# A change to a kernel

A Trainium2 kernel in raw Bass for eight cores. Each change is traced through the code before it is run; then its result is given, and at the end why.

## The inputs

From the reference program:

~~~python
kernel_name = 'mk_decoder_preln_d2_seqx_r8_c76c82'
~~~

The reference program's inputs, by name, type and shape, before any split over the cores:

~~~text
x: float32 [4, 256, 256]
ctx_512: float32 [4, 1601, 64]
L0_attn_W_qkvz: float32 [256, 12288]
L0_attn_W_ba: float32 [256, 64]
L0_attn_conv_w: float32 [8192, 4]
L0_attn_dt_bias: float32 [32]
L0_attn_A_log: float32 [32]
L0_attn_norm_weight: float32 [128]
L0_attn_W_out: float32 [4096, 256]
L0_xattn_Wq: float32 [2048, 256]
L0_xattn_w_kc_q: float32 [16, 128, 192]
L0_xattn_w_kc_kv: float32 [16, 128, 64]
L0_xattn_W_qr: float32 [16, 192, 64]
L0_xattn_W_kr: float32 [16, 64, 64]
L0_xattn_Wo: float32 [256, 2048]
L0_ffn_w_gate: float32 [1024, 256]
L0_ffn_w_up: float32 [1024, 256]
L0_ffn_w_down: float32 [256, 1024]
L1_attn_Wq: float32 [256, 256]
L1_attn_Wk: float32 [64, 256]
L1_attn_Wv: float32 [64, 256]
L1_attn_Wp: float32 [256, 256]
L1_xattn_Wq: float32 [256, 256]
L1_xattn_Wkv_expand: float32 [512, 64]
L1_xattn_Wout: float32 [256, 256]
L1_ffn_gate_weight: float32 [64, 256]
L1_ffn_w_gate: float32 [64, 256, 96]
L1_ffn_w_up: float32 [64, 256, 96]
L1_ffn_w_down: float32 [64, 96, 256]
~~~

## The kernel

This version passes the check below. Parts that the changes do not touch are left out, as marked.

~~~python
import math
from contextlib import ExitStack
import concourse.bass as bass
import concourse.mybir as mybir
F32, BF16 = mybir.dt.float32, mybir.dt.bfloat16
ALU = mybir.AluOpType
ACT = mybir.ActivationFunctionType
AX_X = mybir.AxisListType.X
P = 128
CORES = 8
B, SEQ, D = 4, 256, 256
KD = D // P
# ... lines 13 to 17 left out
class Shared:
# ... lines 19 to 25 left out
        self.bank = ctx.enter_context(nc.psum_tensor("bank", [P, 8, BANK], F32))
    def sb(self, name, shape):
        return self.ctx.enter_context(self.nc.sbuf_tensor(name, shape, F32))
    def sem(self, name):
        self.sems.append(self.nc.alloc_semaphore(name=name))
        return self.sems[-1]
# ... lines 32 to 50 left out
def layer_norm(nc, m, tag, tiles, fetch=None):
# ... lines 52 to 54 left out
    with ExitStack() as tmp:
        def sb(name, shape):
            return tmp.enter_context(nc.sbuf_tensor(f"{tag}_{name}", shape, F32))
# ... lines 58 to 60 left out
        with nc.Block() as block:
# ... lines 62 to 92 left out
            def _(act):
                for j, t in enumerate(tiles):
                    act.wait_ge(s_tr, j + 1)
                    nc.scalar.activation(m.xnT[:, :, P * t:P * t + P],
                                         m.bank[:, t, 0:KD * P].rearrange("p (k n) -> p k n", k=KD),
                                         ACT.Copy).then_inc(s_copied, 1)
                act.wait_ge(s_copied, n)
SLOTS_RING = 4
AT_S = SLOTS_RING * 2304
# ... lines 102 to 110 left out
class Norms:
    def __init__(self, nc, m):
# ... lines 113 to 115 left out
        self.s_stat, self.s_mv, self.s_eps, self.s_rstd, self.s_xn, self.s_tr, self.s_done = (
            nc.alloc_semaphore(name=f"norm_{n}") for n in ("stat", "mv", "eps", "rstd", "xn", "tr", "done"))
# ... lines 118 to 121 left out
class LayerNorm:
# ... lines 123 to 149 left out
    def copy(self, act, t):
        act.wait_ge(self.n.s_tr, self.count[t])
        self.nc.scalar.activation(self.m.xnT[:, :, P * t:P * t + P],
                                  self.m.bank[:, self.banks[t], 0:KD * P].rearrange("p (k n) -> p k n", k=KD),
                                  ACT.Copy).then_inc(self.n.s_done, 1)
    def wait(self, eng, t):
        eng.wait_ge(self.n.s_done, self.count[t])
class Room:
    def __init__(self, nc, ctx, cols):
        self.t, self.cols = ctx.enter_context(nc.sbuf_tensor("room", [P, cols], F32)), cols
    def part(self, at, *dims):
        size = 1
        for n in dims:
            size *= n
        assert at + size <= self.cols
        flat = self.t[:, at:at + size]
        names = "abcd"[:len(dims)]
        return flat.rearrange(f"p ({' '.join(names)}) -> p {' '.join(names)}", **dict(zip(names, dims)))
HK, GR, HW = 16, 2, P
HV = HK * GR
TAPS = 4
J = 4
# ... lines 172 to 175 left out
POOL = {"w": KD * J * QKV, "raw": (2 + GR) * J * (TAPS - 1 + SEQ), "ct0": (2 + GR) * J * SEQ, "z0": NT * GR * HW,
        "wz": KD * J * ZW}
class Pool:
    def __init__(self, m):
        self.t = m.sb("pool", [P, sum(POOL.values())])
    def part(self, name):
        names = list(POOL)
        at = sum(POOL[n] for n in names[:names.index(name)])
        return self.t[:, at:at + POOL[name]]
class DeltaGates:
    ROWS = ROUNDS * GR * C * J
    def __init__(self, nc, m, ctx, d, gates):
# ... lines 188 to 190 left out
        def sb(name, shape, dt=F32):
            return ctx.enter_context(nc.sbuf_tensor(f"dg_{name}", shape, dt))
# ... lines 193 to 198 left out
        self.parts = sb("parts", [self.ROWS, 3, P], BF16)
# ... lines 200 to 227 left out
    def vector(self, dve):
# ... lines 229 to 265 left out
        v.tensor_tensor(self.rest[:, 0], self.turned, self.parts[:, 0], ALU.subtract).then_inc(s["r1"], 1)
        dve.wait_ge(s["r1"], 1)
        v.tensor_copy(self.parts[:, 1], self.rest[:, 0]).then_inc(s["p1"], 1)
        dve.wait_ge(s["p1"], 1)
        v.tensor_tensor(self.parts[:, 2], self.rest[:, 0], self.parts[:, 1], ALU.subtract).then_inc(s["r2"], 1)
# ... lines 271 to 275 left out
    def scalar(self, act):
# ... lines 277 to 290 left out
        a.activation(self.parts[:, 0], self.turned, ACT.Copy).then_inc(s["p0"], 1)
class Count:
    def __init__(self, sem, names):
        self.sem, self.n = sem, len(names)
# ... lines 295 to 298 left out
    def after(self, e, name):
        return e * self.n + self.index[name] + 1 + 2 * self.n
def delta_attention(nc, m, norm, d, pool, fold, norms):
    s_w, s_wz = m.sem("dn_w"), m.sem("dn_wz")
    s_wqk, s_cst, s_cw = m.sem("dn_w_qk"), m.sem("dn_cst"), [m.sem(f"dn_cw{s}") for s in range(2)]
    with ExitStack() as tmp:
        def sb(name, shape):
            return tmp.enter_context(nc.sbuf_tensor(f"dn_{name}", shape, F32))
# ... lines 307 to 312 left out
        def fetch_weights(sp):
# ... lines 314 to 316 left out
            sp.dma_start(w[:, :, :, 2 * HW:QKV], d["dn_w"][0, :, :, :, 2 * HW:QKV]).then_inc(s_w, 16)
# ... lines 318 to 320 left out
def delta_rounds(nc, m, d, gates, first_gates, w, wz, cw, constants, s_w, s_wqk, s_wz, s_cw, s_cst, pool, fold, norms):
    GS = [(h, c) for h in range(GR) for c in range(C)]
    SG = [(h, c) for c in range(C) for h in range(GR)]
    TOP = 6
# ... lines 325 to 327 left out
    NCH = len(CH)
# ... lines 329 to 331 left out
    PJ = [("p", ch, hf) for ch in CH for hf in range(2)]
    FRONT += [("v", g) for g in range(4)] + [("n", c) for c in range(C)] + PJ[:2] + [("pad", 0)] + PJ[2:4]
    FILL = dict(zip(range(1, TOP), PJ[4:] + [("z", 0)]))
# ... lines 335 to 342 left out
    ZJ = [("z", q) for q in range(4)]
    SUMS = [("sr",), ("ss",)] + [("a", g) for g in range(4)]
# ... lines 345 to 348 left out
    FOLD_A = dict(enumerate([PJ[0], PJ[2]] + [FILL[l] for l in range(1, TOP)] + [("z", 1)]))
    FOLD_B = dict(enumerate([PJ[3]] + [("pad", l) for l in range(1, TOP)] + [("z", 2), ("sr",), ("z", 3)], 1))
    assert list(FOLD_A) == list(range(fold.PAIRS)) and list(FOLD_B) == list(range(1, fold.STEPS))
    FOLD_READ = {job: (fold.read_a, i + 1) for i, job in FOLD_A.items()}
    FOLD_READ.update((job, (fold.read_b, i)) for i, job in FOLD_B.items())
    EARLY = 2
    V_PROJ = [("conv", ch, i, j) for ch in CH for i in range(1, TAPS) for j in range(J)]
    A_PROJ = [("raw", ch, hf) for ch in CH for hf in range(2)]
# ... lines 357 to 362 left out
    V_AHEAD = ["ss"] + [("e", g) for g in range(4)]
# ... lines 364 to 375 left out
    G_AHEAD = ["r", "nk", "rq", "r2", "c2"] + [("ec", g) for g in range(4)]
# ... lines 377 to 380 left out
    pj, vj, aj = (Count(m.sem(f"dn_proj_{n}"), s) for n, s in (("pe", PJ + ZJ), ("dve", V_PROJ), ("act", A_PROJ)))
    qj = Count(m.sem("dn_sums_pe"), SUMS)
# ... lines 383 to 385 left out
    vh, ph = Count(m.sem("dn_ahead_dve"), V_AHEAD), Count(m.sem("dn_ahead_pool"), G_AHEAD)
# ... lines 387 to 390 left out
    LAST_CONV = V_PROJ[-1]
# ... lines 392 to 417 left out
    fold.bank_a = {i: bank_of(job) for i, job in FOLD_A.items()}
    fold.bank_b = {i: bank_of(job) for i, job in FOLD_B.items()}
# ... lines 420 to 429 left out
    def last_round(e):
        return e == ROUNDS - 1
    with ExitStack() as tmp:
        def sb(name, shape):
            return tmp.enter_context(nc.sbuf_tensor(f"dn_{name}", shape, F32))
        wo = sb("wo", [HW, J, GR, D])
        ones = sb("ones", [P, 32])
        rows = tmp.enter_context(nc.sbuf_tensor("dn_rows", [3, 4 * J * P], BF16))
# ... lines 438 to 440 left out
        raw = pool.part("raw").rearrange("p (c j t) -> p c j t", c=NCH, j=J)
# ... lines 442 to 464 left out
        S = sb("S", [HW, GR, J, HW])
# ... lines 466 to 485 left out
        with nc.Block() as block:
            @block.sync
            def _(sp):
# ... lines 489 to 491 left out
                for e in range(ROUNDS):
                    s = e % 2
                    if not first(e):
                        sp.wait_ge(vj.sem, vj.after(e - 2, LAST_CONV))
# ... lines 496 to 501 left out
                    sp.wait_ge(qj.sem, qj.after(e - 1, ("a", 3)))
                    for n in range(3):
                        sp.dma_start(rows[n:n + 1, :], first_gates.parts[4 * J * e:4 * J * e + 4 * J, n, :]).then_inc(s_rows, 16)
                    if not last_round(e):
                        sp.wait_ge(pj.sem, pj.after(e, PJ[-1]))
                        sp.dma_start(w, d["dn_w"][e + 1]).then_inc(s_w, 16)
                    else:
# ... lines 509 to 511 left out
                        sp.wait_ge(vj.sem, vj.after(e, LAST_CONV))
                        sp.wait_ge(qj.sem, qj.after(e, ("sr",)))
# ... lines 514 to 516 left out
                    sp.dma_start(wo[:], d["dn_wo"][e]).then_inc(s_wo, 16)
                for i in range(fold.SLOTS, fold.PAIRS):
                    sp.wait_ge(fold.s_b, i - 2)
                    fold.load(sp, i)
            @block.tensor
            def _(pe):
                pe.sem_inc(pj.sem, pj.credit())
                pe.sem_inc(qj.sem, qj.credit())
                pe.sem_inc(pm.sem, pm.credit())
                first_gates.tensor_logits(pe)
                def take(job, e, now):
                    n = RING.index(job)
                    if first(e) and job in PROJ:
                        return FIRST.get(job, n % 8)
                    k, r = n - 8, now
                    if k < 0:
                        k, r = k + len(RING), now - 1
                    while (RING[k] not in FOLD_READ if last_round(r) and RING[k] in PROJ else
                           RING[k][0] == "pad" and not (last_round(r) and RING[k] in FOLD_READ)):
                        k -= 8
                        if k < 0:
                            k, r = k + len(RING), r - 1
                    if last_round(r) and RING[k] in FOLD_READ:
                        pe.wait_ge(*FOLD_READ[RING[k]])
                    elif RING[k] in PROJ:
                        if RING[k][0] == "p":
                            pe.wait_ge(aj.sem, aj.after(r + 1, ("raw",) + RING[k][1:]))
                        elif RING[k][0] == "z":
                            pe.wait_ge(zj.sem, zj.after(r + 1, RING[k]))
                        elif RING[k][0] == "sr":
                            pe.wait_ge(gh.sem, gh.after(r + 1, ("sr",)))
                        elif RING[k][0] == "a":
                            pe.wait_ge(vh.sem, vh.after(r + 1, ("e", RING[k][1])))
                        else:
                            pe.wait_ge(vh.sem, vh.after(r + 1, "ss"))
                    else:
                        c_, step = reader(RING[k])
                        pe.wait_ge(c_.sem, c_.after(r, step))
                    return n % 8
                def gate_job(e, s, job):
                    if first(e):
                        for had in [p for p in PJ if FIRST[p] == FIRST[job]]:
                            pe.wait_ge(aj.sem, aj.after(0, ("raw",) + had[1:]))
# ... lines 560 to 578 left out
                def decay_rows(e, g):
# ... lines 580 to 587 left out
                    nc.tensor.matmul(m.bank[:, bank, :], ones3[:], rows[:, J * P * g:J * P * g + J * P],
                                     start=True, stop=True).then_inc(qj.sem, 1)
                def sum_rows(e):
# ... lines 591 to 595 left out
                    last.then_inc(qj.sem, 1)
                def sum_columns(e):
                    bank = take(("ss",), e, e - 1)
                    pe.wait_ge(gh.sem, gh.after(e, ("sr",)))
                    for i in range(4):
                        last = nc.tensor.transpose(m.bank[:, bank, P * i:P * i + P], srow[:, P * i:P * i + P], m.ident[:, 0, :])
                    last.then_inc(qj.sem, 1)
                def project(e, jobs):
                    if not first(e):
                        pe.wait_ge(s_w, e * 16 + 16)
                    for n, job in ((PJ.index(p), p) for p in jobs):
                        bank = take(job, e, e - 1)
                        if first(e):
                            pe.wait_ge(s_wqk if job[1] < 2 else s_w, 16)
# ... lines 610 to 612 left out
                            for had in [p for p in PJ[:n] if FIRST[p] == bank]:
                                pe.wait_ge(aj.sem, aj.after(0, ("raw",) + had[1:]))
# ... lines 615 to 625 left out
                def front(e, s):
# ... lines 627 to 634 left out
                    for c in range(C):
                        bank = take(("qk", c), e, e)
# ... lines 637 to 640 left out
                    bank = take(("k",), e, e)
# ... lines 642 to 644 left out
                    for g, (h, c) in enumerate(GS):
                        bank = take(("v", g), e, e)
# ... lines 647 to 649 left out
                                                       ct[s][:, 2 + h, j, P * c:P * c + P], m.ident[:, 0, :])
                        last.then_inc(pm.sem, 1)
                    for c in range(C):
                        bank = take(("n", c), e, e)
                        pe.wait_ge(vm.sem, vm.after(e, ("w0", c)))
                        nc.tensor.matmul(m.bank[:, bank, 0:2 * PR * 32], swap[:], w0[:, c].rearrange("p m n -> p (m n)"),
                                         start=True, stop=True).then_inc(pm.sem, 1)
                    if not last_round(e):
                        project(e + 1, PJ[:4])
                    else:
                        folded(0)
# ... lines 661 to 670 stand in the diff
                        return take(name, e, e)
                    def ahead(name):
                        if last_round(e):
                            return
                        if name[0] == "p":
                            project(e + 1, [name])
                        else:
                            gate_job(e + 1, 1 - s, name)
                    def two_banks(name):
                        first_bank = job(name + (0,))
                        assert job(name + (1,)) == first_bank + 1
# ... lines 682 to 816 left out
            def _(act):
# ... lines 818 to 838 left out
                def silu(e, s, ch):
                    act.wait_ge(vj.sem, vj.after(e, ("conv", ch, TAPS - 1, J - 1)))
# ... lines 841 to 845 left out
                def sums(e):
                    act.wait_ge(qj.sem, qj.after(e, ("sr",)))
                    nc.scalar.activation(srow, m.bank[:, bank_of(("sr",)), :], ACT.Copy).then_inc(gh.sem, 1)
                def raw_copy(e, ch, hf):
                    act.wait_ge(vj.sem, vj.after(e - 1, ("conv", ch, TAPS - 1, J - 1)))
                    act.wait_ge(pj.sem, pj.after(e, ("p", ch, hf)))
                    nc.scalar.activation(raw[:, ch, 2 * hf:2 * hf + 2, TAPS - 1:],
                                         m.bank[:, bank_in(e, ("p", ch, hf)), :].rearrange("p (j t) -> p j t", j=2),
                                         ACT.Copy).then_inc(aj.sem, 1)
                def first_tap(e, s, ch):
# ... lines 856 to 858 left out
                    act.wait_ge(aj.sem, aj.after(e, ("raw", ch, 1)))
# ... lines 860 to 870 left out
                def rest(e, s):
# ... lines 872 to 878 left out
                    def scaled_gates(tiles):
                        act.wait_ge(ph.sem, ph.after(e, "rq"))
# ... lines 881 to 890 left out
                    for l in range(TOP):
# ... lines 892 to 898 left out
                        for c in range(C):
                            src = pair_of(("y", l, c))
                            if l < TOP - 1:
                                nc.scalar.activation(Y[:, c], src, ACT.Copy).then_inc(am.sem, 1)
                            else:
                                nc.scalar.activation(Y[:, c, 1], src[:, 1], ACT.Copy).then_inc(am.sem, 1)
# ... lines 905 to 918 left out
                    for c in range(C):
                        src = pair_of(("x", TOP, c))
                        nc.scalar.activation(Yf[half(0), c, :, :, half(1)].rearrange("p m t n -> p t m n"), src[half(0)],
                                             ACT.Copy, scale=-1.0).then_inc(am.sem, 1)
                    if more:
                        silu(e + 1, 1 - s, 1)
                    for h in range(GR):
                        nc.scalar.activation(S[:, h], bank(("s", h)), ACT.Copy).then_inc(am.sem, 1)
# ... lines 927 to 961 left out
            def _(pool):
                t = nc.gpsimd
                t.memset(raw[:, :, :, 0:TAPS - 1], 0.0).then_inc(s_pad, 1)
# ... lines 965 to 971 left out
                pool.sem_inc(ph.sem, ph.credit())
                pool.wait_ge(s_cst, 48)
                def scaled_decays(e):
                    beta = gates[:, e, 0]
                    pool.wait_ge(vh.sem, vh.after(e, "ss"))
                    t.tensor_tensor(rr[:], ssv[:], m.neghalf[:].rearrange("p (a t) -> p a t", a=2), ALU.pow).then_inc(ph.sem, 1)
                    pool.wait_ge(ph.sem, ph.after(e, "r"))
                    pool.wait_ge(vm.sem, vm.after(e - 1, ("u1", GR - 1)))
                    t.tensor_tensor(nk[:], ssv[:, 1], rr[:, 1], ALU.mult).then_inc(ph.sem, 1)
                    t.tensor_scalar(rq[:], rr[:, 0], float(HW) ** -0.5, None, ALU.mult).then_inc(ph.sem, 1)
                    t.tensor_tensor(r2[:], rr[:, 1], rr[:, 1], ALU.mult).then_inc(ph.sem, 1)
                    pool.wait_ge(ph.sem, ph.after(e, "r2"))
                    t.tensor_tensor(c2[:], beta, r2[:].unsqueeze(2).to_broadcast([P, NT, GR]), ALU.mult).then_inc(ph.sem, 1)
                    pool.wait_ge(ph.sem, ph.after(e, "c2"))
                    for g, (h, c) in enumerate(SG):
                        pool.wait_ge(vh.sem, vh.after(e, ("e", g)))
# ... lines 988 to 993 stand in the diff
                    t.tensor_copy(x, eye.unsqueeze(1).to_broadcast([P, 2 * C * PR, N64])).then_inc(gm.sem, 1)
                def rest(e, s):
                    for h in range(GR):
                        pool.wait_ge(vm.sem, vm.after(e, ("ks", h)))
                        t.tensor_tensor(R[:, h], vp[:, h, 1::C, :], ks[:, h], ALU.subtract).then_inc(gm.sem, 1)
                    def rms(c, h):
                        pool.wait_ge(vm.sem, vm.after(e, ("ms", c, h)))
                        t.tensor_tensor(rx[:, h, c], ssx[:, h, c], m.neghalf[:, 0:4], ALU.pow).then_inc(gm.sem, 1)
                        pool.wait_ge(gm.sem, gm.after(e, ("rp", c, h)))
                        t.tensor_tensor(xn[:, 2 * h + c], xg[:, h, c::C, :], cols(rx[:, h, c]), ALU.mult).then_inc(gm.sem, 1)
# ... lines 1004 to 1011 left out
                    if not last_round(e):
# ... lines 1013 to 1017 left out
            def _(dve):
                t = nc.vector
                dve.sem_inc(vj.sem, vj.credit())
# ... lines 1021 to 1024 left out
                def tap(e, s, ch, i, heads):
                    if i == 1:
                        dve.wait_ge(tj.sem, tj.after(e, ("tap", ch)))
                    for j in heads:
                        if i > 1:
                            dve.wait_ge(vj.sem, vj.after(e, ("conv", ch, i - 1, j)))
                        t.scalar_tensor_tensor(out=ct[s][:, ch, j], in0=raw[:, ch, j, i:i + SEQ],
                                               scalar=cw[s][:, j, ch, i:i + 1], in1=ct[s][:, ch, j],
                                               op0=ALU.mult, op1=ALU.add).then_inc(vj.sem, 1)
# ... lines 1034 to 1043 left out
                def front(e, s):
# ... lines 1045 to 1048 left out
                    def triangle(c):
                        src = bank(("kk", c))
                        for h in range(GR):
                            dve.wait_ge(ph.sem, ph.after(e, ("ec", SG.index((h, c)))))
# ... lines 1053 to 1078 left out
                def norms(e):
                    n = bank_of(("ss",))
                    dve.wait_ge(qj.sem, qj.after(e, ("ss",)))
# ... lines 1082 to 1084 left out
                def decays(e, numbers):
                    dve.wait_ge(ph.sem, ph.after(e - 1, ("ec", 3)))
                    for g in numbers:
                        h, c = SG[g]
                        dve.wait_ge(qj.sem, qj.after(e, ("a", g)))
# ... lines 1090 to 1096 left out
                def rest(e, s):
# ... lines 1098 to 1162 left out
                    if not last_round(e):
                        norms(e + 1)
                    for n in range(4):
                        if n and not n % 2 and not last_round(e):
                            decays(e + 1, range(4))
                        tile = m.x[:, n // 2, :]
                        dve.wait_ge(pm.sem, pm.after(e, ("out", n)))
                        dve.wait_ge(vm.sem, vm.after(e, ("x+", n - 1)) if n % 2 else vm.after(e - 1, ("x+", n + 1)))
                        t.tensor_tensor(tile, m.bank[:, bank_of(("out", n)), 0:D], tile, ALU.add).then_inc(vm.sem, 1)
                        if last_round(e) and n % 2:
                            dve.wait_ge(vm.sem, vm.after(e, ("x+", n)))
                            nxt.statistics(dve, n // 2)
                            nxt.scale(dve, n // 2)
                rounds(dve, front, project, rest, gates_ahead)
L, LR, CQ, KW = 64, 64, 192, P
# ... lines 1178 to 1184 stand in the diff
    def __init__(self, nc, m, d, pool):
# ... lines 1186 to 1241 stand in the diff
        if i >= 2:
# ... lines 1243 to 1257 stand in the diff
                last = t.tensor_copy(self.wfold[:, i - 2, :, :, a, :], src)
        last.then_inc(self.read_b, 1)
def latent_attention(nc, m, d, pool, fold, room, nxt):
    LEN = CONTEXT
    LT = (LEN + P - 1) // P
    LAST = LEN - (LT - 1) * P
    UNITS = HEADS * C
    END_BANKS = (7, 2)
    PER = 2 * C
    Q4 = LEN // 4
# ... lines 1268 to 1280 left out
    at = 0
    parts = {}
    for name, dims in (("rot", (LEN,)), ("prob", (2, LEN)), ("q2", (HEADS, SEQ)), ("kv", (LT, L)), ("nh", (2, 2)), ("nm", (2,)),
                       ("ss", (2, 3)), ("tot", (2,)), ("rec", (2,)), ("turned", (4, (LEN + 1) // 2)), ("cT", (PAIRS, SEQ))):
        parts[name] = room.part(at, *dims)
# ... lines 1286 to 1298 left out
    def tensor(pe):
# ... lines 1300 to 1316 left out
        pe.wait_ge(s_qc, PAIRS)
        pe.wait_ge(s_kh, 2)
        pe.wait_ge(s_tk, 1)
        def scores(u):
            head, t = u // C, u % C
            for half in range(2):
                if u:
                    pe.wait_ge(s_ex, 3 * (u - 1) + (1 if half == 0 else 3))
                for c in (2 * half, 2 * half + 1):
                    rows, (at, width) = slice(L * (c % 2), L * (c % 2) + L), CHUNKS[c]
                    nc.tensor.matmul(m.bank[:, c, 0:width], q2[rows, head, P * t:P * t + P],
                                     rot[rows, at:at + width], start=True, stop=True).then_inc(s_sc, 1)
# ... lines 1329 to 1357 left out
        def context_of_tile(t, tiles):
            for lt in tiles:
                k = min(P, LEN - P * lt)
                for h in range(2):
                    at = SEQ * h + P * t
# ... lines 1363 to 1367 left out
        def outputs(pairs, tiles):
            for i in pairs:
                for t in tiles:
                    pe.wait_ge(s_ctc, i + 1 + (t if i == PAIRS - 1 else 0))
# ... lines 1372 to 1386 left out
        pe.wait_ge(s_pa, 2 * PER * PAIRS)
        pe.wait_ge(s_pd, 2 * PER * PAIRS)
        pe.wait_ge(s_ctc, PAIRS - 1)
# ... lines 1390 to 1395 left out
    def scalar(act):
        for n in range(PAIRS):
            if n == PAIRS // 2:
                act.wait_ge(s_kt, 1)
                nc.scalar.activation(rot[0:L, HALF:LEN], rot[L:2 * L, HALF:LEN], ACT.Copy).then_inc(s_kh, 1)
            act.wait_ge(s_q, n + 1)
            nc.scalar.activation(q2[:, 2 * n:2 * n + 2, :],
                                 m.bank[:, 4 + n % 2, :].rearrange("p (h n) -> p h n", h=2),
                                 ACT.Copy).then_inc(s_qc, 1)
        def copy(v, n):
            act.wait_ge(s_tr, 4 * v + n + 2)
            nc.scalar.activation(PT[:, v // PER % 2, 4 * n:4 * n + 4, P * (v % PER):P * (v % PER) + P],
                                 m.bank[:, 4 + (n + 1) % 3, :].rearrange("p (a t) -> p a t", a=4),
                                 ACT.Copy).then_inc(s_pa, 1)
        for u in range(UNITS + 1):
# ... lines 1411 to 1427 left out
            if u > PER and u % PER == 0:
                p = u // PER - 2
                act.wait_ge(s_pv, p + 1)
                nc.scalar.activation(cT[:, p, :], m.bank[:, 7, 0:SEQ], ACT.Copy).then_inc(s_ctc, 1)
        for t in range(C):
            act.wait_ge(s_pv, PAIRS + t)
            nc.scalar.activation(cT[:, PAIRS - 1, P * t:P * t + P], m.bank[:, END_BANKS[t], P * t:P * t + P],
                                 ACT.Copy).then_inc(s_ctc, 1)
        for t in range(C):
            nxt.copy(act, t)
    def vector(dve):
# ... lines 1439 to 1444 left out
        for rows, at in halves:
# ... lines 1446 to 1448 left out
        t.tensor_copy(rot[L:2 * L, 0:LEN - HALF], rot[0:L, 0:LEN - HALF]).then_inc(s_kh, 1)
# ... lines 1450 to 1453 left out
        nc.vector.tensor_copy(kv[0:LAST, LT - 1, 0:L],
                              m.bank[0:LAST, 7, L * (LT - 9):L * (LT - 8)]).then_inc(s_tk, 1)
        for u in range(UNITS + 1):
# ... lines 1457 to 1466 left out
            if u:
                v = u - 1
                at = slice(P * (v % PER), P * (v % PER) + P)
# ... lines 1470 to 1472 left out
                nc.vector.tensor_copy(PT[0:LAST, v // PER % 2, LT - 1, at], m.bank[0:LAST, 4, 0:P]).then_inc(s_pd, 1)
# ... lines 1474 to 1499 left out
class MlpWeights:
# ... lines 1501 to 1505 left out
    def load(self, eng):
        for dst, src in ((self.gate, "f0_gate"), (self.up, "f0_up"), (self.down, "f0_down")):
            eng.dma_start(dst[:], self.d[src]).then_inc(self.loaded, 16)
# ... lines 1509 to 1583 left out
G, GH, HD = 4, 4, 16
WIDE_HD = 32
class AttentionWeights:
# ... lines 1587 to 1591 left out
    def load(self, eng):
        for n, src in self.names.items():
            eng.dma_start(self.held[n][:], src).then_inc(self.loaded, 16)
class ContextKeys:
    def __init__(self, nc, ctx, weights):
# ... lines 1597 to 1600 left out
        self.zero, self.projected, self.copied = (nc.alloc_semaphore(name=f"ctx_{n}") for n in ("zero", "projected", "copied"))
    def project(self, nc, m, pe):
        W = self.weights.held
# ... lines 1604 to 1608 left out
    def project_values(self, nc, m, pe):
        W = self.weights.held
# ... lines 1611 to 1614 left out
    def copy_keys(self, nc, m, act):
        act.wait_ge(self.projected, 1)
        for half in range(2):
            nc.scalar.activation(self.kT[:, 2 * half:2 * half + 2, :],
                                 m.bank[:, half, :].rearrange("p (g t) -> p g t", g=2), ACT.Copy).then_inc(self.copied, 1)
    def copy_values(self, nc, m, act):
        act.wait_ge(self.zero, 1)
        act.wait_ge(self.projected, 2)
        nc.scalar.activation(self.V[:, :, :, 0:HD], m.bank[:, 5, :].rearrange("p (c h n) -> p c h n", c=C, n=HD),
                             ACT.Copy).then_inc(self.copied, 1)
def causal_attention(nc, m, tag, weights, mask, mask_loaded, context, keys_of, room, norm, nxt):
    SCALE = float(HD) ** -0.5
    W = weights.held
    wq, wk, wv, wo = W["wq"], W["wk"], W["wv"], W["wo"]
# ... lines 1629 to 1642 left out
    S = room.part(AT_S, G, GH, SEQ)
# ... lines 1644 to 1652 left out
    def score(g):
        first, at = GH * (g % 2), SEQ * (g // 2)
# ... lines 1655 to 1663 left out
    def zeros():
        nc.gpsimd.memset(V[:, :, :, HD:WIDE_HD], 0.0).then_inc(s_zero, 1)
        nc.gpsimd.memset(keys_of.V[:, :, :, HD:WIDE_HD], 0.0).then_inc(keys_of.zero, 1)
# ... lines 1667 to 1669 left out
    def gpsimd(pool):
        for g in range(G):
            pool.wait_ge(s_rc, g + 1)
            normalise(nc.gpsimd, g, slice(0, GH if g < G - 1 else GH // 2)).then_inc(s_pn, 1)
        nxt.power(pool, OWN)
    def tensor(pe):
# ... lines 1676 to 1695 left out
        def scores(g):
            for r in range(GH):
                rows = slice(32 * r, 32 * r + 32)
# ... lines 1699 to 1771 left out
    def scalar(act):
        if context:
            act.wait_ge(s_q, 1)
            nc.scalar.activation(qT, queries(0), ACT.Copy, scale=SCALE).then_inc(s_qs, 1)
        else:
            act.wait_ge(s_zero, 1)
            act.wait_ge(s_v, 1)
            nc.scalar.activation(V[:, :, :, 0:HD], m.bank[:, VALUES, 0:C * VH * HD].rearrange("p (c h n) -> p c h n", c=C, h=VH),
                                 ACT.Copy).then_inc(s_vc, 1)
# ... lines 1781 to 1787 left out
        def turned_copy(g):
# ... lines 1789 to 1791 left out
            nc.scalar.activation(PT[:, g % 2, 0], turned(g, 0), ACT.Copy).then_inc(s_pa, 1)
        def context_of(g):
            act.wait_ge(s_pv, g + 1)
            nc.scalar.activation(OT[:, g, :], m.bank[:, CONTEXTS[g], 0:P], ACT.Copy).then_inc(s_otc, 1)
# ... lines 1796 to 1802 left out
    def vector(dve):
# ... lines 1804 to 1848 left out
        normalise(nc.vector, G - 1, slice(GH // 2, GH)).then_inc(s_dn, 1)
# ... lines 1850 to 1856 left out
    return Programs(tensor, scalar, vector, gpsimd, zeros=zeros)
EXPERTS, TOP, EW = 64, 8, 96
# ... lines 1859 to 1861 left out
GW = EG * EW
HT = GW // P
UPS = KD * 2 * GW
STEP_COLS = UPS + HT * D
class ExpertWeights:
# ... lines 1867 to 1876 left out
    def load(self, eng, e):
        eng.dma_start(self.ring[e % self.slots], self.d["m1_w"][e]).then_inc(self.loaded[e % self.slots], 16)
    def load_first(self, eng):
        eng.dma_start(self.route[:], self.d["m1_route"]).then_inc(self.route_loaded, 16)
        for e in range(self.slots):
            self.load(eng, e)
    def wait(self, eng, e):
        eng.wait_ge(self.loaded[e % self.slots], 16 * (e // self.slots) + 16)
    def side(self, e, side, k):
        at = (2 * k + side) * GW
        return self.ring[e % self.slots][:, at:at + GW]
    def down(self, e, c):
        at = UPS + c * D
        return self.ring[e % self.slots][:, at:at + D]
def experts(nc, m, w, room, norm, out, s_out):
    s_gu, s_sg, s_wg, s_h, s_ht, s_htc, s_y, s_x = (
        m.sem(f"moe_{n}") for n in ("gu", "sg", "wg", "h", "ht", "htc", "y", "x"))
    s_lg, s_cp, s_mx, s_rep, s_sel, s_sub, s_exp, s_em, s_sum, s_rec, s_w = (
        m.sem(f"rt_{n}") for n in ("lg", "cp", "mx", "rep", "sel", "sub", "exp", "em", "sum", "rec", "w"))
    at = AT_S
    parts = {}
# ... lines 1898 to 1900 left out
        parts[name] = room.part(at, *dims)
# ... lines 1902 to 1951 left out
    def scalar(act):
        act.wait_ge(s_sub, 1)
        nc.scalar.activation(ex[:], ex[:], ACT.Exp).then_inc(s_exp, 1)
        for e in range(STEPS + 1):
# ... lines 1956 to 1961 left out
            if e:
# ... lines 1963 to 1966 left out
                nc.scalar.activation(hT[:, v % 2], m.bank[:, 4 + v % 2, 0:GW].rearrange("p (c t) -> p c t", c=HT),
                                     ACT.Copy).then_inc(s_htc, 1)
    def gpsimd(pool):
        pool.wait_ge(s_w, 1)
# ... lines 1971 to 1977 left out
    def vector(dve):
# ... lines 1979 to 1995 left out
        nc.vector.tensor_scalar(weight[:], em[:], rec[:], None, ALU.mult).then_inc(s_w, 1)
# ... lines 1997 to 2008 left out
        self.sync, self.finished, self.zeros = sync, finished, zeros
def program(nc, d, out):
    with ExitStack() as ctx:
# ... lines 2012 to 2015 left out
        fold = LatentFold(nc, m, d, pool)
# ... lines 2017 to 2079 left out
def kernel(**inputs):
# ... lines 2081 to 2085 left out
    arrays = {"ident4": np.tile(np.eye(P, dtype=np.float32), (1, 4))}
# ... lines 2087 to 2090 left out
    sides = [inputs[n].reshape(STEPS, EG, KD, P, EW).transpose(0, 3, 2, 1, 4).reshape(STEPS, P, KD, 1, GW)
             for n in ("L1_ffn_w_gate", "L1_ffn_w_up")]
    down = inputs["L1_ffn_w_down"].reshape(STEPS, HT, P, D).transpose(0, 2, 1, 3)
    arrays["m1_w"] = np.concatenate([np.concatenate(sides, 3).reshape(STEPS, P, UPS), down.reshape(STEPS, P, -1)], 2)
    def heads32(w, swap):
        w = w.reshape(G, GH, HD, -1)
        if swap:
            w = np.concatenate([w[:, :, HD // 2:], w[:, :, :HD // 2]], 2)
        wide = np.zeros((G, GH, 32, w.shape[3]), w.dtype)
        wide[:, :, :HD] = w
        return wide.reshape(G, P, -1).transpose(0, 2, 1)
    def versions(w):
        return np.stack([rows_first(heads32(w, s)) for s in (False, True)], 3)
    def tiles(w):
        return w.reshape(KD, P, w.shape[1]).transpose(1, 0, 2)
    arrays["a1_wq"] = versions(inputs["L1_attn_Wq"])
    arrays["a1_wk"] = versions(np.repeat(inputs["L1_attn_Wk"].reshape(G, 1, HD, D), GH, 1))
    def outputs32(w):
        wide = np.zeros((G, GH, WIDE_HD, D), w.dtype)
        wide[:, :, :HD] = w.T.reshape(G, GH, HD, D)
        return wide.reshape(G, P, D).transpose(1, 0, 2)
    arrays["a1_wv"], arrays["a1_wo"] = tiles(inputs["L1_attn_Wv"].T), outputs32(inputs["L1_attn_Wp"])
    arrays["x1_wq"] = rows_first(heads32(inputs["L1_xattn_Wq"], False))[:, :, :, None]
    arrays["x1_wk"] = heads32(inputs["L1_xattn_Wkv_expand"][:D], False).transpose(1, 0, 2)[:, :, None, None]
    arrays["x1_wv"] = inputs["L1_xattn_Wkv_expand"][D:].T[:, None]
    arrays["x1_wo"] = outputs32(inputs["L1_xattn_Wout"])
# ... lines 2117 to 2124 stand in the diff
    LEN = inputs["ctx_512"].shape[1]
    inv = (1.0 / np.float32(10000.0) ** (np.arange(0, L, 2, dtype=np.float32) / np.float32(L))).astype(np.float32)
    freqs = np.arange(LEN, dtype=np.float32)[:, None] * inv[None, :]
    sink = np.repeat(np.sin(freqs), 2, axis=-1)
    cosT = np.repeat(np.cos(freqs), 2, axis=-1).T
    sinT = np.concatenate([-sink[:, :L // 2], sink[:, L // 2:]], -1).T
    def both_halves(table):
        half = (LEN + 1) // 2
        return np.concatenate([table[:, :half], table[:, LEN - half:]], 0)
    w = inputs["L0_attn_W_qkvz"].reshape(KD, P, ROUNDS, J, QKV + ZW).transpose(2, 1, 0, 3, 4)
    arrays["dn_w"], arrays["dn_wz"] = w[..., :QKV], w[..., QKV:]
    wba = inputs["L0_attn_W_ba"].reshape(D, HK, 2, GR).transpose(0, 2, 1, 3).reshape(D, 2 * HV)
    arrays["dn_wba"] = tiles(wba)
    arrays["dn_dt"], arrays["dn_alog"] = inputs["L0_attn_dt_bias"], inputs["L0_attn_A_log"]
    cw = inputs["L0_attn_conv_w"].reshape(-1, HW, TAPS)
    cw = np.concatenate([cw[:HK, None], cw[HK:2 * HK, None], cw[2 * HK:].reshape(HK, GR, HW, TAPS)], 1)
    arrays["dn_cw"] = cw.reshape(ROUNDS, J, 2 + GR, HW, TAPS).transpose(0, 3, 1, 2, 4)
    arrays["dn_wo"] = inputs["L0_attn_W_out"].reshape(ROUNDS, J, GR, HW, D).transpose(0, 3, 1, 2, 4)
    arrays["dn_nw"] = inputs["L0_attn_norm_weight"].reshape(HW, 1)
    arrays["dn_upper"] = np.triu(np.ones((P, P), np.float32))
    row, col = np.arange(P)[:, None], np.arange(P)[None, :]
# ... lines 2146 to 2148 left out
    arrays["dn_masks"] = np.stack(masks + [row == col], 1).astype(np.float32)
    arrays["dn_swap"] = np.eye(P, dtype=np.float32)[np.arange(P) ^ 1]
# ... lines 2151 to 2155 left out
    for core in range(CORES):
# ... lines 2157 to 2178 left out
~~~

## The check

Each version is built for the chip and then run in the instruction-level simulator with its race detector on. The run must end, and the outputs must be finite and agree with the reference within bounds. A version can fail by a data race, a semaphore race, a deadlock, NaN or inf, wrong values, a read of memory that it has not written, or a refusal by the build. The simulator fills memory that was never written with NaN and refuses most reads of bytes that still belong to an earlier tile. The race detector takes semaphore waits and drains, with what follows from them, as order. Queue order serves between TensorE's matmuls and transposes, except in the row-tile case below; on another engine it does not order a compute instruction's write after an earlier compute instruction's read, whatever the distance. It also counts as data races, when nothing orders them, two engines on one PSUM bank and 32-partition quadrant, reads included; two matmuls from different row tiles of one tiling mode into one bank and quadrant; and two Pool instructions in which different Q7 cores both read or both write the same 16 partitions, the cores being counted from each operand's start partition. A wait on an engine's compute instruction covers its earlier compute instructions. Most reads of SBUF or PSUM bytes last written under another tensor's name are refused, padding included.

## Change 1, to the kernel above

~~~diff
--- before.py
+++ after.py
@@ -661,10 +661,7 @@
                         folded(1)
                 def folded(i):
                     e = ROUNDS - 1
-                    if i in FOLD_A:
-                        fold.first_products(pe, i, take(FOLD_A[i], e, e))
-                    if i in FOLD_B:
-                        fold.second_products(pe, i, take(FOLD_B[i], e, e))
+                    fold.products(pe, i, lambda: take(FOLD_A[i], e, e), lambda: take(FOLD_B[i], e, e))
                 def rest(e, s):
                     q, k = ct[s][:, 0], ct[s][:, 1]
                     def job(name):
@@ -988,6 +985,11 @@
                         at = 2 * h + c
                         t.tensor_tensor(Ec[:, at], E[:, at], cols(c2[:, c::C, h]), ALU.mult).then_inc(ph.sem, 1)
                 def front(e, s):
+                    if last_round(e):
+                        pool.wait_ge(vj.sem, vj.after(e, LAST_CONV))
+                        pool.wait_ge(qj.sem, qj.after(e, ("sr",)))
+                        pool.wait_ge(ph.sem, ph.after(e, ("ec", 3)))
+                        fold.zeros(pool)
                     pool.wait_ge(pm.sem, pm.after(e - 1, ("xt", 1, GR - 1)))
                     pool.wait_ge(pm.sem, pm.after(e - 1, ("out", 3)))
                     x = X.rearrange("p c m t n -> p (c m t) n")
@@ -1178,7 +1180,7 @@
 CONTEXT = 1601
 HEADS = 16
 PAIRS = HEADS // 2
-LOW = 2 * (CQ + L + KW)
+LOW = CQ + 2 * L + KW
 TALL = 2 * (KW + D + L + D)
 class LatentFold:
     PAIRS, STEPS, SLOTS = PAIRS, PAIRS + 2, 4
@@ -1186,56 +1188,62 @@
         self.nc, self.m, self.d = nc, m, d
         self.wfold = pool.part("ct0").rearrange("p (i k h a n) -> p i k h a n", i=PAIRS, k=KD, h=2, a=2)
         self.wouts = pool.part("wz").rearrange("p (i n) -> p i n", i=PAIRS)
-        two_pairs = [pool.part("w"), pool.part("raw")]
-        self.tall = [two_pairs[n // 2][:, n % 2 * TALL:n % 2 * TALL + TALL] for n in range(self.SLOTS)]
-        self.low = [two_pairs[n // 2][:, 2 * TALL:2 * TALL + LOW] for n in range(self.SLOTS)]
-        at = 2 * TALL + LOW
-        self.f1A = two_pairs[0][:, at:at + 4 * L].rearrange("p (b h n) -> p b h n", b=2, h=2)
-        self.f2 = two_pairs[0][:, at + 4 * L:at + 8 * L].rearrange("p (b h n) -> p b h n", b=2, h=2)
-        self.f1B = two_pairs[1][:, at:at + 2 * L].rearrange("p (h n) -> p h n", h=2)
-        self.s_a, self.s_b, self.read_a, self.read_b = (m.sem(f"fold_{n}") for n in ("a", "b", "read_a", "read_b"))
+        parts = [pool.part("w"), pool.part("raw")]
+        self.tall = [parts[n // 2][:, n % 2 * TALL:n % 2 * TALL + TALL] for n in range(self.SLOTS)]
+        self.low = [parts[n // 2][:, 2 * TALL + n % 2 * LOW:2 * TALL + n % 2 * LOW + LOW] for n in range(self.SLOTS)]
+        at = 2 * (TALL + LOW)
+        self.f1A = parts[0][:, at:at + 4 * L].rearrange("p (b h n) -> p b h n", b=2, h=2)
+        self.f1B = parts[1][:, at:at + 4 * L].rearrange("p (b h n) -> p b h n", b=2, h=2)
+        self.f2 = [p[:, at + 4 * L:at + 6 * L].rearrange("p (h n) -> p h n", h=2) for p in parts]
+        self.s_a, self.s_b, self.read_a, self.read_b, self.s_zero = (
+            m.sem(f"fold_{n}") for n in ("a", "b", "read_a", "read_b", "zero"))
         self.s_w = [m.sem(f"fold_w{n}") for n in range(self.SLOTS)]
-    def rows(self, i):
-        return slice(L * (i % 2), L * (i % 2) + L)
-    def low_part(self, at, width, i, h):
-        return self.low[i % self.SLOTS][self.rows(i), 2 * at + h * width:2 * at + (h + 1) * width]
+    def low_part(self, at, width, i):
+        return self.low[i % self.SLOTS][:, at:at + width]
     def tall_part(self, at, width, i, h):
         return self.tall[i % self.SLOTS][:, 2 * at + h * width:2 * at + (h + 1) * width]
     def load(self, eng, i):
         n = i % self.SLOTS
-        eng.dma_start(self.low[n][self.rows(i)], self.d["mla_low"][i]).then_inc(self.s_w[n], 16)
+        eng.dma_start(self.low[n], self.d["mla_low"][i]).then_inc(self.s_w[n], 16)
         eng.dma_start(self.tall[n], self.d["mla_tall"][i]).then_inc(self.s_w[n], 16)
-    def first_products(self, pe, i, bank):
+    def zeros(self, pool):
+        for h in range(2):
+            if h:
+                pool.wait_ge(self.s_zero, h)
+            self.nc.gpsimd.memset(self.f1B[L * h:L * h + L, :, 1 - h, :], 0.0).then_inc(self.s_zero, 1)
+        pool.wait_ge(self.s_zero, 2)
+    def products(self, pe, i, bank_a, bank_b):
         nc, m = self.nc, self.m
-        pe.wait_ge(self.s_w[i % self.SLOTS], i // self.SLOTS * 32 + 32)
-        for h in range(2):
-            wqr, wkr = self.low_part(0, CQ, i, h), self.low_part(CQ, L, i, h)
-            nc.tensor.matmul(m.bank[:, bank, L * h:L * h + L], wqr[:, 0:P], wkr, start=True, stop=True)
-            nc.tensor.matmul(m.bank[self.rows(i), bank, 2 * L + L * h:3 * L + L * h], wqr[:, P:CQ], wkr,
-                             start=True, stop=True)
-        for h in range(2):
-            wkv, wo = self.tall_part(KW + D, L, i, h), self.tall_part(KW + D + L, D, i, h)
-            last = nc.tensor.matmul(m.bank[L * h:L * h + L, bank, 4 * L:4 * L + D], wkv, wo, start=True, stop=True)
-        last.then_inc(self.s_a, 1)
-    def second_products(self, pe, i, bank):
-        nc, m = self.nc, self.m
-        n = i - 1
-        if n < PAIRS:
-            pe.wait_ge(self.read_a, n + 1)
+        second, third = i - 1, i - 2
+        if i < PAIRS:
+            a = bank_a()
+            pe.wait_ge(self.s_w[i % self.SLOTS], i // self.SLOTS * 32 + 32)
+            wqr, wkr = self.low_part(0, CQ, i), self.low_part(CQ, 2 * L, i)
             for h in range(2):
-                out = m.bank[:, bank, L * h:L * h + L]
-                nc.tensor.matmul(out, self.tall_part(0, KW, n, h), self.f1A[:, n % 2, h, :], start=True, stop=False)
-                last = nc.tensor.matmul(out, self.low_part(CQ + L, KW, n, h), self.f1B[self.rows(n), h, :],
-                                        start=False, stop=True)
-        n = i - 2
-        if n >= 0:
-            pe.wait_ge(self.read_b, n + 1)
-            for k in range(KD):
+                nc.tensor.matmul(m.bank[L * h:L * h + L, a, 2 * L + L * h:3 * L + L * h], wqr[:, P:CQ], wkr[:, L * h:L * h + L],
+                                 start=True, stop=True)
+            for h in range(2):
+                wkv, wo = self.tall_part(KW + D, L, i, h), self.tall_part(KW + D + L, D, i, h)
+                nc.tensor.matmul(m.bank[L * h:L * h + L, a, 4 * L:4 * L + D], wkv, wo, start=True, stop=True)
+            nc.tensor.matmul(m.bank[:, a, 0:2 * L], wqr[:, 0:P], wkr, start=True, stop=True).then_inc(self.s_a, 1)
+        if i:
+            b = bank_b()
+            if third >= 0:
+                pe.wait_ge(self.read_b, third + 1)
+                for k in range(KD):
+                    for h in range(2):
+                        at = 2 * L + 2 * L * k + L * h
+                        last = nc.tensor.matmul(m.bank[:, b, at:at + L], self.tall_part(KW, D, third, h)[:, P * k:P * k + P],
+                                                self.f2[third % 2][:, h, :], start=True, stop=True)
+            if second < PAIRS:
+                pe.wait_ge(self.read_a, second + 1)
+                pe.wait_ge(self.s_zero, 2)
+                nc.tensor.matmul(m.bank[:, b, 0:2 * L], self.low_part(CQ + 2 * L, KW, second),
+                                 self.f1B[:, second % 2].rearrange("p h n -> p (h n)"), start=True, stop=False)
                 for h in range(2):
-                    at = 2 * L + 2 * L * k + L * h
-                    last = nc.tensor.matmul(m.bank[:, bank, at:at + L], self.tall_part(KW, D, n, h)[:, P * k:P * k + P],
-                                            self.f2[:, n % 2, h, :], start=True, stop=True)
-        last.then_inc(self.s_b, 1)
+                    last = nc.tensor.matmul(m.bank[:, b, L * h:L * h + L], self.tall_part(0, KW, second, h),
+                                            self.f1A[:, second % 2, h, :], start=False, stop=(h == 1))
+            last.then_inc(self.s_b, 1)
     def copy_first(self, act, i):
         nc, bank = self.nc, self.m.bank
         act.wait_ge(self.s_a, i + 1)
@@ -1243,15 +1251,16 @@
             act.wait_ge(self.s_b, i - 1)
         n = self.bank_a[i]
         nc.scalar.activation(self.f1A[:, i % 2], bank[:, n, 0:2 * L].rearrange("p (h n) -> p h n", h=2), ACT.Copy)
-        nc.scalar.activation(self.f1B[self.rows(i)],
-                             bank[self.rows(i), n, 2 * L:4 * L].rearrange("p (h n) -> p h n", h=2), ACT.Copy)
+        for h in range(2):
+            rows = slice(L * h, L * h + L)
+            nc.scalar.activation(self.f1B[rows, i % 2, h, :], bank[rows, n, 2 * L + L * h:3 * L + L * h], ACT.Copy)
         nc.scalar.activation(self.wouts[:, i, :], bank[:, n, 4 * L:4 * L + D], ACT.Copy).then_inc(self.read_a, 1)
     def copy_second(self, dve, i):
         t, bank = self.nc.vector, self.m.bank
         dve.wait_ge(self.s_b, i)
         n = self.bank_b[i]
         if i - 1 < PAIRS:
-            last = t.tensor_copy(self.f2[:, (i - 1) % 2], bank[:, n, 0:2 * L].rearrange("p (h n) -> p h n", h=2))
+            last = t.tensor_copy(self.f2[(i - 1) % 2], bank[:, n, 0:2 * L].rearrange("p (h n) -> p h n", h=2))
         if i >= 2:
             src = bank[:, n, 2 * L:2 * L + KD * 2 * L].rearrange("p (k h n) -> p k h n", k=KD, h=2)
             for a in range(2):
@@ -2117,8 +2126,11 @@
     def pairs(w):
         return w.reshape(PAIRS, 2, w.shape[1], w.shape[2]).transpose(0, 2, 1, 3).reshape(PAIRS, w.shape[1], -1)
     wcq = inputs["L0_xattn_w_kc_q"].transpose(0, 2, 1)
-    arrays["mla_low"] = np.concatenate([pairs(inputs["L0_xattn_W_qr"].transpose(0, 2, 1)),
-                                        pairs(inputs["L0_xattn_W_kr"].transpose(0, 2, 1)), pairs(wcq[:, P:])], -1)
+    apart = np.zeros((PAIRS, 2, L, 2, L), np.float32)
+    for h in range(2):
+        apart[:, h, :, h] = inputs["L0_xattn_W_kr"].transpose(0, 2, 1)[h::2]
+    arrays["mla_low"] = np.concatenate([inputs["L0_xattn_W_qr"].transpose(0, 2, 1).reshape(PAIRS, P, CQ),
+                                        apart.reshape(PAIRS, P, 2 * L), wcq[:, P:].reshape(PAIRS, P, KW)], -1)
     arrays["mla_tall"] = np.concatenate([pairs(wcq[:, :P]), pairs(inputs["L0_xattn_Wq"].reshape(HEADS, P, D)),
                                          pairs(inputs["L0_xattn_w_kc_kv"]),
                                          pairs(inputs["L0_xattn_Wo"].T.reshape(HEADS, P, D))], -1)
~~~

### Trace

1. Hunks in order.
- `folded`: one call to `fold.products` with two lambdas over `take`.
- Pool `front`: in the last round three waits, then `fold.zeros(pool)`.
- `LOW`: becomes CQ + 2L + KW = 192 + 128 + 128 = 448 (was 768, shared by two pairs).
- `LatentFold.__init__`: new offsets for `low`, `f1A`, `f1B`, `f2`; new semaphore `s_zero`.
- `low_part`, `load`: all 128 partitions.
- `zeros`: two memsets into `f1B`.
- `products`: merges both product steps; contractions run over 128 rows; the third products precede the second ones.
- `copy_first`: two half-partition copies into `f1B`; `copy_second`: `f2` is now a list.
- Host: `mla_low` is [PAIRS, 128, 448] with `apart` block diagonal.

2. Space. `TALL` = 2·(128+256+64+256) = 1408. `at` = 2·(1408+448) = 3712. `f1A`/`f1B` take 256, to 3968; `f2` takes 128, to 4096. "w" holds KD·J·QKV = 2·4·512 = 4096 columns, and "raw" 4·4·259 = 4144. Both fit, "w" exactly. Slot 0's tall is 0:1408, slot 1's 1408:2816, the lows 2816:3264 and 3264:3712. Nothing overlaps.

3. Host layout. `W_qr` transposed is (HEADS, L, CQ), and its reshape to (PAIRS, P, CQ) puts row h·64+l. `apart[:, h, :, h]` is basic indexing of shape (PAIRS, L, L), assigned heads 2i+h through `[h::2]`; reshaped it has rows (h l) and columns (h n). `wcq[:, P:]` is (HEADS, 64, KW), reshaped to rows (h c). Widths 192+128+128 match `LOW` and the reads at 0, CQ and CQ+2L.

4. Is the arithmetic unchanged? `wqr[:, 0:P]` against block-diagonal `wkr` gives, in column block h, only head h's product: the old f1A. `wqr[:, P:CQ]` against `wkr[:, L*h:L*h + L]` gives head h's 64 rows, at partitions 64h and columns 128+64h. `copy_first` reads exactly `bank[rows, n, 2 * L + L * h:3 * L + L * h]` into `f1B[rows, i % 2, h, :]`. The 128-row product with `f1B` as [128, (h n)] sums head h's rows plus zeros. The two `f1A` products add the rest. The values agree.

5. PSUM flags in bank b. At i = 2 the four third products with start=True go to columns 128:384, then the second group starts on 0:128 and two start=False matmuls add to 0:64 and 64:128. The Trainium skill's page on PSUM says first_mm clears the written bits of the whole bank in its quadrants, but not the data. The third products are complete single matmuls, so losing their bits costs nothing; the wide start sets the bits of 0:128 and nothing clears them before the two adds. In bank a every matmul is start and stop over disjoint bytes.

6. Row tiles: each operand now starts at partition 0 with 128 rows. Outputs at partition 64 are column tiles only. No two row tiles meet in a bank.

7. Completion. `s_a` moves to the wide matmul issued last; the Trainium skill's TensorE page states that matmuls start and complete in program order, so `s_a` covers the five others too.

8. PE trips. i=0: A only, no `s_b`. i=1: third = -1, second = 0; waits read_a 1 and s_zero 2; s_b becomes 1. i=2: waits read_b 1, read_a 2. i=7: third 5, second 6. i=8: no A; third 6, second 7, waits read_a 8. i=9: third 7; second = 8 is skipped; `last` is set by the third loop. Total s_b is 9, as before. The assertions on FOLD_A (0..7) and FOLD_B (1..9) match the branch conditions, so no lambda meets a missing key, and take A still precedes take B.

9. Reuse of buffers. `copy_first(i)` waits s_b i-1, which products(i-1) gives after reading `f1A`/`f1B` of i-2, the same parity. `copy_second(i)` writes `f2[(i-1) % 2]`, last read as third i-3 in products(i-1); it waits s_b i. Load i (4..7) waits s_b i-2: products(i-2) read tall of i-4 as third, and low of i-4 was last read in products(i-3). All close. The guard in front of the `s_b` wait in `copy_first` is unchanged.

10. Are the zeros ready, and not overwritten? The memset for h=0 writes partitions 0:64, head block 1; h=1 writes 64:128, head block 0; both buffers each. `copy_first` writes the opposite blocks, so later trips leave the zeros alone. Act's write and the memset are not ordered against each other, but their bytes are disjoint. The DMA slots end at 3712, below `f1B`. PE's `pe.wait_ge(self.s_zero, 2)` orders the read.

11. Does the memset hit live raw data? Columns 3712:3968 hold channel 3's heads 2 and 3. DVE taps are covered by `vj.after(e, LAST_CONV)`. Act's `raw_copy` and first tap precede those taps through the waits on aj and tj. The "sr" wait covers the sums reading from this area, if they do. The Pool pad memset lies far earlier on the same engine, and a wait on a later Pool increment covers it. The new `f2[1]` at 3968:4096 is written after s_b, which follows s_zero. `f2[0]` in "w" also follows PE's last projection through s_b.

12. Q7 cores. The memset at start partition 64 gives partitions 64..79 to another core. `pool.wait_ge(self.s_zero, h)` before it covers every earlier Pool instruction, and the wait for 2 fences those after it. The h=0 memset keeps the ordinary mapping. Both are fp32 in SBUF, legal for Pool.

13. Can it deadlock? Pool `front` of the last round needs ("ec", 3), "sr" and the last convolution of that round. Where `scaled_decays(e)` is called is left out; its wait on ("u1") of e-1, the name G_AHEAD and the unconditional use of "ec" by DVE's `triangle` point to the preceding round's `rest`. PE in `front` reads `ct[s][:, 2 + h]` for ("v", g) before it folds, so the convolutions do not depend on the fold. Needed ("a", g) work is also ahead work of the round before. PE stalls at `folded(1)` only after ("n", c), which itself follows `triangle` and thus ec. There is no cycle in the printed lines.

14. Order inside B: PE now waits read_b before read_a. DVE's `copy_second(i-1)` waits only s_b i-1, and Act's `copy_first(i-1)` needs s_a and earlier s_b, so neither depends on the later wait.

15. Weighing. No fault was found. The riskiest new access is the Pool memset into "raw", closed by `pool.wait_ge(vj.sem, vj.after(e, LAST_CONV))` and, for PE, by `pe.wait_ge(self.s_zero, 2)`. The remaining doubt is the unprinted Pool schedule and any unseen user of the raw columns. A pass is forecast.

Verdict before the run: it passes the check (chance of passing: 87 in 100).

### Result

The version passed the check. It also gave the right result on a Trainium2 chip.

## Why change 1 passed

A near version failed with a data race:

~~~text
RaceCondition: Serialization hazard (Pool instruction with Q7 core 4 writing SBUF partitions 64-79 then Pool instruction with Q7 core 0 writing SBUF partitions 64-79): the earlier instruction is Pool instruction #86 and engine Pool is only synchronized with Pool instructions through #82 when the current instruction issues; two Q7 cores both reading, or both writing, the same 16 SBUF partitions at the same time can corrupt data and hang the Pool engine (seen on trn2 hardware). Make the Pool engine wait for the earlier instruction's completion before it issues the current one.
Earlier instruction:
[cut]
~~~

From that version to this one:

~~~diff
--- before.py
+++ after.py
@@ -989,5 +989,6 @@
                         pool.wait_ge(vj.sem, vj.after(e, LAST_CONV))
                         pool.wait_ge(qj.sem, qj.after(e, ("sr",)))
-                        fold.zeros()
+                        pool.wait_ge(ph.sem, ph.after(e, ("ec", 3)))
+                        fold.zeros(pool)
                     pool.wait_ge(pm.sem, pm.after(e - 1, ("xt", 1, GR - 1)))
                     pool.wait_ge(pm.sem, pm.after(e - 1, ("out", 3)))
@@ -1206,7 +1207,10 @@
         eng.dma_start(self.low[n], self.d["mla_low"][i]).then_inc(self.s_w[n], 16)
         eng.dma_start(self.tall[n], self.d["mla_tall"][i]).then_inc(self.s_w[n], 16)
-    def zeros(self):
+    def zeros(self, pool):
         for h in range(2):
+            if h:
+                pool.wait_ge(self.s_zero, h)
             self.nc.gpsimd.memset(self.f1B[L * h:L * h + L, :, 1 - h, :], 0.0).then_inc(self.s_zero, 1)
+        pool.wait_ge(self.s_zero, 2)
     def products(self, pe, i, bank_a, bank_b):
         nc, m = self.nc, self.m
~~~

The easiest place to break is the pair of Pool memsets in `zeros`. A Pool instruction counts its Q7 cores from the operand's start partition. For h=0, starting at partition 0, partitions 64-79 would belong to core 4, but that memset stops at 63. For h=1, starting at partition 64, core 0 writes 64-79. An earlier full-height Pool instruction, such as the `Ec` product, has core 4 on those same partitions, so program order alone leaves two cores writing 64-79. The message states this rule for the pair.

The near version's message reports exactly that: core 4 writing 64-79, then core 0, with Pool synchronized only through #82 against #86. The earlier instruction is likely one of the `Ec` products of `scaled_decays`; its listing is cut off.

Here `pool.wait_ge(ph.sem, ph.after(e, ("ec", 3)))` covers those products and the Pool work before them. `pool.wait_ge(self.s_zero, h)` orders the second memset after the first and, by the check's rule on waits, after the Pool work before that, and `pool.wait_ge(self.s_zero, 2)` holds the following full-height `t.tensor_copy(x, eye...)`, in which core 4 again writes 64-79, until the start-64 memset is complete.

The trace in hindsight. The forecast was right. Step 12 decided it: it named the start-64 memset, the other core on 64-79 and the two `s_zero` waits. Its claim that `pool.wait_ge(self.s_zero, h)` "covers every earlier Pool instruction" agrees with the check's rule on waits. It did not name the added wait on ("ec", 3) as a core fence; step 13 treated that wait only as a deadlock risk.

Steps 2 to 6 and 8, recounted, hold: 448, 1408, 3712, 4096 and nine `s_b` increments. Step 7 miscounts: four matmuls, not five, precede the wide one in bank a (two with `wqr[:, P:CQ]`, two with `wkv`). Its conclusion that `s_a` covers them all stands.

Step 11 leaned on left-out readers of "raw" ("if they do") and step 13 on the left-out call of `scaled_decays`. The run settles these for the checker, and the correct chip result agrees.

To carry over. When a Pool instruction starting at partition 64 is added among full-height ones, check that a wait on Pool's own completion stands between it and its Pool neighbours on both sides, since the start partition shifts which core holds which partitions.
